# A change to a kernel

A Trainium2 kernel in raw Bass. Each change is traced through the code before it is run; then its result is given, and at the end why.

## The inputs

The reference program's inputs, by name, type and shape:

~~~text
L0_attn_x: float32 [4, 512, 128]
L0_attn_mask: int32 [4, 128]
L0_attn_Wq: float32 [128, 128]
L0_attn_bq: float32 [128]
L0_attn_Wk: float32 [128, 128]
L0_attn_bk: float32 [128]
L0_attn_Wv: float32 [128, 128]
L0_attn_bv: float32 [128]
L0_attn_Wo: float32 [128, 128]
L0_attn_bo: float32 [128]
L0_attn_embK: float32 [129, 8]
L0_attn_embV: float32 [129, 8]
L0_ffn_w_gate: float32 [352, 128]
L0_ffn_w_up: float32 [352, 128]
L0_ffn_w_down: float32 [128, 352]
~~~

## The kernel

This version passes the check below. Parts that the changes do not touch are left out, as marked.

~~~python
from contextlib import ExitStack
import concourse.bass as bass
from concourse import mybir
F32 = mybir.dt.float32
BF16 = mybir.dt.bfloat16
U32 = mybir.dt.uint32
ALU = mybir.AluOpType
ACT = mybir.ActivationFunctionType
AX = mybir.AxisListType
B, S, H = 4, 512, 128
NH, DK = 16, 8
MRP = 64
VOCAB = 2 * MRP + 1
F = 352
BLK = 16
P = 128
QT = S // P
UNITS = B * QT
HEADS = UNITS * NH
GRP = 4
GROUPS = HEADS // GRP
PAIRS = [(0, 0), (0, 1), (1, 0), (1, 1), (0, 2), (2, 0)]
ROWS = len(PAIRS) * DK
KCOLS = S + 3 * P
QKCOLS = S + KCOLS
HALF = 2 * P
WIN = 2 * P
AHEAD = 3
LRING = 4
PRING = 2 * NH
BRING = 4
DRING = 2
XT = 3 * P - 1
FCH = [(0, P), (P, P), (2 * P, F - 2 * P)]
LN_EPS = 1e-5
TINY = 1e-12
BELOW_ONE = 1.0 - 2.0 ** -24
ROUND = 0.75 * 2.0 ** 23
EXPONENT = 0x7F800000
BIG = 3.0e38
LAG_EXP, LAG_T, LAG_EV, LAG_PV = 1, 3, 4, 8
UNIT_JOBS = {"xq": 7, "gate": 8, "up": 10, "ht": 30, "down": 32, "pvt": 28, "at": 41, "wo": 47}
BATCH_JOBS = {"xn": 1, "q": 4, "v": 17, "k": 20}
RELV, RELV_SLOTS = 20, 12
RELV_STEPS = 16
W_SLOT = 3
TAIL = 52
SLOTS = HEADS - NH + TAIL
def due(n, offset):
    u, o = divmod(n - offset, NH)
    return u if o == 0 and 0 <= u < UNITS else None
def due_batch(n, offset):
    b, o = divmod(n - offset, QT * NH)
    return b + 1 if o == 0 and 0 <= b < B - 1 else None
def plan_jobs():
    jobs = [("wqk", -1), ("xn", 0), ("q", 0), ("k", 0), ("v", 0)]
    for n in range(SLOTS):
        if 0 <= n - W_SLOT < 3:
            jobs.append(("wffn", n - W_SLOT))
        jobs += [(name, due(n, at)) for name, at in UNIT_JOBS.items() if due(n, at) is not None]
        jobs += [(name, due_batch(n, at)) for name, at in BATCH_JOBS.items() if due_batch(n, at) is not None]
    return {job: i for i, job in enumerate(jobs)}
def build(nc, x, Wq, bq, Wk, bk, Wv, bv, Wo, bo, embK, embV, w_gate, w_up, w_down, out):
    JOB = plan_jobs()
    x_u = x.rearrange("b (t p) h -> (b t) p h", p=P)
    out_u = out.rearrange("b (t p) h -> (b t) p h", p=P)
    with ExitStack() as ctx:
        def sb(name, shape, dt=F32):
            return ctx.enter_context(nc.sbuf_tensor(name, shape, dt))
        def bank(name):
            return ctx.enter_context(nc.psum_tensor(name, [P, 512], F32))
        def sem(name):
            return ctx.enter_context(nc.semaphore(name))
        d_parts = nc.dram_tensor("d_parts", (2, 3, P, QKCOLS), BF16).ap()
        d_skew = nc.dram_tensor("d_skew", (BRING, GRP, P, WIN), F32).ap()
        d_embv = nc.dram_tensor("d_embv", (XT, DK), F32).ap()
        d_ends = nc.dram_tensor("d_ends", (2, NH, DK), F32).ap()
        d_table = nc.dram_tensor("d_table", (len(PAIRS), DK, P), BF16).ap()
# ... lines 79 to 81 left out
        own_row = sb("own_row", [P, GRP])
        wT = sb("wT", [P, 4, P])
        gate_up_w = sb("gate_up_w", [P, 2, F])
        down_w = sb("down_w", [P, 3, P])
        rel_k = sb("rel_k", [2 * ROWS, P], BF16)
        rel_vl = sb("rel_vl", [P, P * DK])
        rel_vr = sb("rel_vr", [P, P * DK])
        ends_col = sb("ends_col", [P, 2])
        bias_col = sb("bias_col", [P, 4])
        v_bias = sb("v_bias", [P, 3, P])
        bo_row = sb("bo_row", [P, P])
        eps = sb("eps", [P, 1])
        xn = sb("xn", [P, UNITS, P])
        xnT = sb("xnT", [P, S + MRP])
        qk32 = sb("qk32", [P, QKCOLS])
        qk_parts = sb("qk_parts", [P, 3, QKCOLS], BF16)
        q_st = sb("q_st", [2 * ROWS, 2, NH, HALF], BF16)
        k_st = sb("k_st", [2 * ROWS, 2, NH // 2, KCOLS], BF16)
        vv = sb("vv", [P, 2, 7, NH, DK + 1])
        d_rows = sb("d_rows", [P, DRING, GRP, P])
        steps = sb("steps", [P, GRP, P])
        win = sb("win", [P, BRING, GRP, WIN])
        lrow = sb("lrow", [P, LRING, S])
        mins = sb("mins", [P, 8, 4])
        pT = sb("pT", [P, PRING, QT, P])
        amax = sb("amax", [P, 2, F // BLK])
        qscale = sb("qscale", [P, 2, F // BLK])
        qrecip = sb("qrecip", [P, 2, F // BLK])
        t_a = sb("t_a", [P, F])
        t_b = sb("t_b", [P, F])
        xq = sb("xq", [P, P])
        xqT = sb("xqT", [P, P])
        f_e = sb("f_e", [P, F])
        f_g = sb("f_g", [P, F])
        hq = sb("hq", [P, F])
        hqT = sb("hqT", [P, 3, P])
        ffn_e = sb("ffn_e", [P, P])
        ffn_f = sb("ffn_f", [P, P])
        ffn_gate = sb("ffn_gate", [P, 2, P])
        pv_sb = sb("pv_sb", [P, 512])
        pv_q = sb("pv_q", [P, NH, DK])
        rinv = sb("rinv", [P, NH])
        relT = sb("relT", [P, NH, GRP, DK])
        att = sb("att", [P, P])
        attT = sb("attT", [P, P])
        x_end = sb("x_end", [P, P])
        y_end = sb("y_end", [P, 2, P])
        spare = pT[:, NH:PRING, :, :].rearrange("p a b c -> p (a b c)")
        WC = 6 * P + F
        w_in = spare[:, 0:WC]
        w_t = spare[:, WC:2 * WC]
        w_m = spare[:, 2 * WC:3 * WC]
        w_att = spare[:, 3 * WC:3 * WC + 4 * P].rearrange("p (a b) -> p a b", b=P)
        xs = spare[:, 4 * WC:4 * WC + UNITS * P].rearrange("p (u h) -> p u h", h=P)
        WB = WC // BLK
        at = 3 * WC + 4 * P
        w_amax = spare[:, at:at + WB]
        w_scale = spare[:, at + WB:at + 2 * WB]
        w_recip = spare[:, at + 2 * WB:at + 3 * WB]
        stats = spare[:, 4 * WC + UNITS * P:4 * WC + UNITS * P + 6 * UNITS].rearrange("p (u s) -> p u s", s=6)
        at = 4 * WC + UNITS * P + 6 * UNITS
        ends_v = spare[:, at:at + 2 * P].rearrange("p (e c) -> p e c", e=2)
        own_src = spare[:, at + 2 * P:at + 3 * P].rearrange("p (a b) -> p a b", b=32)
        et = spare[0:DK, at + 3 * P:at + 3 * P + VOCAB]
        et_d = spare[0:DK, at + 5 * P:at + 6 * P]
        at = at + 6 * P
        et_parts = spare[0:DK, at:at + 3 * P].bitcast(BF16).rearrange("d (a r) -> d a r", a=len(PAIRS))
        at = at + 3 * P
        mv = spare[:, at:at + 2 * UNITS].rearrange("p (u s) -> p u s", s=2)
        rstd = spare[:, at + 2 * UNITS:at + 4 * UNITS].rearrange("p (s u) -> p s u", s=2)
        assert at + 4 * UNITS <= NH * QT * P
        p_s = [bank(f"p_s{i}") for i in range(2)]
        p_t = [bank(f"p_t{i}") for i in range(2)]
        p_r = bank("p_r")
        p_pv = bank("p_pv")
        p_rv = bank("p_rv")
        p_m = bank("p_m")
# ... lines 159 to 209 left out
        t_t = sem("probs_transposed")
        a_t = sem("probs_copied")
        t_pv = sem("pv_group_done")
        t_rv = sem("rel_values_done")
        m_full = sem("job_written")
        m_free = sem("job_read")
        v_q = [sem("quant_x_vector_steps"), sem("quant_h_vector_steps")]
        g_q = [sem("quant_x_pool_steps"), sem("quant_h_pool_steps")]
        v_f = sem("silu_reciprocals")
        g_f = sem("silu_times_up")
        v_o = sem("output_silu_reciprocals")
        g_o = sem("output_gates")
        v_pv = sem("pv_copied")
        v_rel = sem("rel_values_transposed")
        g_att = sem("attention_steps")
        g_end = sem("end_steps")
        quant = [(xq[:, :], xqT[:, :], xq[:, :], P), (t_a[:, :], t_b[:, :], hq[:, :], F)]
        def job_full(eng, name, i):
            eng.wait_ge(m_full, JOB[(name, i)] + 1)
        def job_free(eng, name, i):
            if JOB[(name, i)]:
                eng.wait_ge(m_free, JOB[(name, i)])
        def window_pieces(qt):
            if qt == 0:
                return [(P, None, 320), (0, P, P), (448, MRP, MRP)]
            if qt == QT - 1:
                return [(0, None, 256), (448, None, 64), (256, 0, 192)]
            if qt == 1:
                return [(256, None, 256), (0, 0, 256)]
            return [(0, None, 2), (128, 0, 256)]
        pieces = [len(window_pieces(qt)) for qt in range(QT)]
        def acc_before(n):
            u, h = divmod(n, NH)
            return sum(pieces[v % QT] for v in range(u)) * NH + h * pieces[u % QT]
        def rel_needs(eng, n_group):
            hb = n_group * GRP // (2 * NH)
            eng.wait_ge(s_ql[hb % 2], 16 * 12 * (hb // 2 + 1))
        block = ctx.enter_context(nc.Block())
        @block.sync
        def _(sp):
# ... lines 250 to 274 left out
            def zero_background(i):
                sp.dma_start(d_skew[i].rearrange("g p c -> p g c"),
                             zeros[:, :].unsqueeze(1).to_broadcast([P, GRP, WIN])).then_inc(s_z, 16)
# ... lines 278 to 280 left out
            def write_q_parts(b):
                sp.wait_ge(vg_sub, 4 * b + 2)
                sp.wait_ge(a_cast, 2 * b + 2)
                if b >= 2:
                    sp.wait_ge(s_ql[0], 16 * 12 * (b - 1))
                    sp.wait_ge(s_ql[1], 16 * 12 * (b - 1))
                sp.dma_start(d_parts[b % 2].rearrange("a p c -> p a c")[:, :, 0:S],
                             qk_parts[:, :, 0:S]).then_inc(s_pq[b % 2], 16)
            def write_k_parts(b):
                sp.wait_ge(vg_sub, 4 * b + 4)
                sp.wait_ge(v_cast, 2 * b + 2)
                if b >= 2:
                    sp.wait_ge(s_kl[b % 2], 16 * 12 * (b // 2))
                sp.dma_start(d_parts[b % 2].rearrange("a p c -> p a c")[:, :, S:QKCOLS],
                             qk_parts[:, :, S:QKCOLS]).then_inc(s_pk[b % 2], 16)
            def load_k(b, i):
                if i == 0:
                    sp.wait_ge(s_pk[b % 2], 16 * (b // 2 + 1))
                    if b >= 2:
                        sp.wait_ge(t_s, NH * QT * (b - 1))
                e, g = divmod(i, len(PAIRS))
                r0, a = e * ROWS + g * DK, PAIRS[g][1]
                src = d_parts[b % 2, a].rearrange("(m e d) c -> e d m c", e=2, d=DK)[e, :, :, S:QKCOLS]
                sp.dma_start(k_st[r0:r0 + DK, b % 2, :, :], src).then_inc(s_kl[b % 2], 16)
            def load_q(hb, i):
                b = hb // 2
                if i == 0:
                    sp.wait_ge(s_pq[b % 2], 16 * (b // 2 + 1))
                    sp.wait_ge(g_qz, 1 if hb == 0 else 2)
                    if hb >= 2:
                        sp.wait_ge(t_s, 2 * NH * (hb - 1))
                e, g = divmod(i, len(PAIRS))
                r0, a = e * ROWS + g * DK, PAIRS[g][0]
                c0 = HALF * (hb % 2)
                src = d_parts[b % 2, a].rearrange("(m e d) c -> e d m c", e=2, d=DK)[e, :, :, c0:c0 + HALF]
                sp.dma_start(q_st[r0:r0 + DK, hb % 2, e::2, :], src).then_inc(s_ql[hb % 2], 16)
            def write_d(g):
                sp.wait_ge(g_d, 2 * (g + 1))
                if g < BRING:
                    sp.wait_ge(s_z, 16 * (g + 1))
                if g >= BRING:
                    sp.wait_ge(s_br[g % BRING], 16 * (g // BRING))
                dst = bass.AP(d_skew.tensor, d_skew.offset + (g % BRING) * GRP * P * WIN,
                              [[WIN + 1, P], [P * WIN, GRP], [1, P]])
                sp.dma_start(dst, d_rows[:, g % DRING, :, :]).then_inc(s_dw[g % BRING], 16)
            def load_window(g):
                sp.wait_ge(s_dw[g % BRING], 16 * (g // BRING + 1))
                if g >= BRING:
                    sp.wait_ge(v_l, GRP * (g - BRING + 1))
                sp.dma_start(win[:, g % BRING, :, :], d_skew[g % BRING].rearrange("g p c -> p g c"))\
                  .then_inc(s_br[g % BRING], 16)
# ... lines 332 to 338 left out
            for i in range(12):
                load_k(0, i)
            for g in range(AHEAD):
                write_d(g)
                if g + 1 < BRING:
# ... lines 344 to 352 left out
            for n in range(SLOTS):
                g = n // GRP + AHEAD
                if n % GRP == 2 and AHEAD < g <= GROUPS:
                    write_d(g - 1)
                if n % GRP == 0 and AHEAD + 1 < g <= GROUPS + 1:
                    load_window(g - 2)
                if due_batch(n, 12):
# ... lines 360 to 383 left out
        def _(pool):
# ... lines 385 to 403 left out
            def finish_weights():
                pool.wait_ge(v_w, 7)
                pool.tensor_tensor(w_t, w_t, w_m, ALU.subtract).then_inc(g_w, 1)
                pool.wait_ge(g_w, 1)
                pool.tensor_tensor(w_t.rearrange("p (b k) -> p b k", k=BLK), w_t.rearrange("p (b k) -> p b k", k=BLK),
                                   w_scale.unsqueeze(2).to_broadcast([P, WB, BLK]), ALU.mult).then_inc(g_w, 1)
            def split_first(b, name):
                cast, step, lo, hi = (a_cast, 0, 0, S) if name == "q" else (v_cast, 2, S, QKCOLS)
                pool.wait_ge(cast, 2 * b + 1)
                pool.tensor_tensor(qk32[:, lo:hi], qk32[:, lo:hi], qk_parts[:, 0, lo:hi], ALU.subtract).then_inc(vg_sub, 1)
            def split_second(b, name):
                cast, step, lo, hi = (a_cast, 0, 0, S) if name == "q" else (v_cast, 2, S, QKCOLS)
                pool.wait_ge(vg_sub, 4 * b + step + 1)
                pool.wait_ge(cast, 2 * b + 2)
                pool.tensor_tensor(qk_parts[:, 2, lo:hi], qk32[:, lo:hi], qk_parts[:, 1, lo:hi], ALU.subtract)\
                    .then_inc(vg_sub, 1)
            def quant_t(kind, u, src):
                t, _, _, width = quant[kind]
                nb = width // BLK
                pool.wait_ge(v_q[kind], 6 * u + 3)
                if u:
                    pool.wait_ge(g_q[kind], 3 * u)
                    if kind == 0:
                        pool.wait_ge(m_full, JOB[("xq", u - 1)] + 1)
                pool.tensor_tensor(t.rearrange("p (b k) -> p b k", k=BLK), src.rearrange("p (b k) -> p b k", k=BLK),
                                   qrecip[:, kind, 0:nb].unsqueeze(2).to_broadcast([P, nb, BLK]), ALU.mult)\
                    .then_inc(g_q[kind], 1)
            def finish_quant(kind, u):
                t, m, dst, width = quant[kind]
                nb = width // BLK
                pool.wait_ge(v_q[kind], 6 * (u + 1))
                if u and kind == 1:
                    pool.wait_ge(m_full, JOB[("ht", u - 1)] + 1)
                pool.tensor_tensor(t, t, m, ALU.subtract).then_inc(g_q[kind], 1)
                pool.wait_ge(g_q[kind], 3 * u + 2)
                pool.tensor_tensor(dst.rearrange("p (b k) -> p b k", k=BLK), t.rearrange("p (b k) -> p b k", k=BLK),
                                   qscale[:, kind, 0:nb].unsqueeze(2).to_broadcast([P, nb, BLK]), ALU.mult)\
                    .then_inc(g_q[kind], 1)
            def d_rows_of(g):
                pool.wait_ge(a_r, g + 1)
                if g:
                    pool.wait_ge(g_d, 2 * g)
                rows = d_rows[:, g % DRING, :, :]
                pool.tensor_tensor(steps[:, :, :], band[:, :].unsqueeze(1).to_broadcast([P, GRP, P]),
                                   rows[:, :, 0:1].to_broadcast([P, GRP, P]), ALU.mult).then_inc(g_d, 1)
                pool.wait_ge(g_d, 2 * g + 1)
                pool.tensor_tensor(rows, rows, steps[:, :, :], ALU.add).then_inc(g_d, 1)
            pool.wait_ge(g_band, 3)
            for g in range(AHEAD):
                d_rows_of(g)
            finish_weights()
            for n in range(SLOTS):
                if n % GRP == 1 and AHEAD <= n // GRP + AHEAD - 1 < GROUPS:
                    d_rows_of(n // GRP + AHEAD - 1)
                u = due(n, 3)
                if u is not None:
                    quant_t(0, u, xn[:, u, :])
                u = due(n, 6)
                if u is not None:
                    finish_quant(0, u)
                u = due(n, 13)
                if u is not None:
                    pool.wait_ge(v_f, 4 * u + 4)
                    pool.wait_ge(m_free, JOB[("up", u)] + 1)
                    pool.tensor_tensor(f_g[:, :], f_g[:, :], f_e[:, :], ALU.mult).then_inc(g_f, 1)
                u = due(n, 16)
                if u is not None:
                    quant_t(1, u, f_g[:, :])
                u = due(n, 20)
                if u is not None:
                    finish_quant(1, u)
                u = due(n, 42)
                if u is not None:
                    pool.wait_ge(v_o, 2 * u + 2)
                    if u >= 2:
                        pool.wait_ge(g_end, 2 * (u - 1))
                    pool.tensor_tensor(ffn_gate[:, u % 2, :], ffn_f[:, :], ffn_e[:, :], ALU.mult).then_inc(g_o, 1)
                v = due(n, 38)
                if v is not None:
                    pool.wait_ge(v_rel, v + 1)
                    if v == 0:
                        pool.wait_ge(v_const, 3)
                    pool.wait_ge(m_free, JOB[("pvt", v)] + 1)
                    own = own_row[:, :].unsqueeze(1).unsqueeze(3).to_broadcast([P, NH, GRP, DK])
                    pool.tensor_tensor(relT[:, :, :, :], relT[:, :, :, :], own, ALU.mult).then_inc(g_att, 1)
                    for i in range(GRP):
                        pool.wait_ge(g_att, 6 * v + 1 + i)
                        pool.tensor_tensor(pv_q[:, :, :], pv_q[:, :, :], relT[:, :, i, :], ALU.add).then_inc(g_att, 1)
                    pool.wait_ge(g_att, 6 * v + 5)
                    if v:
                        pool.wait_ge(m_full, JOB[("at", v - 1)] + 1)
                    pool.tensor_tensor(att[:, :].rearrange("p (h d) -> p h d", d=DK), pv_q[:, :, :],
                                       rinv[:, :].unsqueeze(2).to_broadcast([P, NH, DK]), ALU.mult).then_inc(g_att, 1)
                v = due(n, 49)
                if v is not None:
                    y = y_end[:, v % 2, :]
                    pool.wait_ge(m_free, JOB[("wo", v)] + 1)
                    pool.wait_ge(g_o, v + 1)
                    pool.tensor_tensor(y, y, ffn_gate[:, v % 2, :], ALU.mult).then_inc(g_end, 1)
                    pool.wait_ge(g_end, 2 * v + 1)
                    pool.wait_ge(s_xe, 16 * (v + 1))
                    pool.tensor_tensor(y, y, x_end[:, :], ALU.add).then_inc(g_end, 1)
                b = due_batch(n, BATCH_JOBS["q"] + 3)
                if b:
                    split_first(b, "q")
                b = due_batch(n, BATCH_JOBS["q"] + 7)
# ... lines 510 to 518 left out
        def _(act):
# ... lines 520 to 524 left out
            def copy_xnT(b):
                if b:
                    act.wait_ge(m_full, JOB[("v", b - 1)] + 1)
                    act.wait_ge(m_full, JOB[("k", b - 1)] + 1)
                job_full(act, "xn", b)
                act.activation(xnT[:, 0:S], p_m[:, :], ACT.Copy)
                act.activation(xnT[:, S:S + MRP], p_m[:, 0:MRP], ACT.Copy).then_inc(m_free, 1)
            def copy_q(b):
                if b:
                    act.wait_ge(vg_sub, 4 * b - 2)
                else:
                    act.wait_ge(s_bias, 16 * 2)
                job_full(act, "q", b)
                act.activation(qk32[:, 0:S], p_m[:, :], ACT.Identity, bias=bias_col[:, 0:1]).then_inc(m_free, 1)
            def copy_k(b):
                job_full(act, "k", b)
                if b:
                    act.wait_ge(vg_sub, 4 * b)
                else:
                    act.wait_ge(v_kb, 1)
                act.activation(qk32[:, S:S + 448], p_m[:, MRP:S], ACT.Identity, bias=bias_col[:, 3:4])
                act.activation(qk32[:, S + 448:2 * S], p_m[:, 0:MRP], ACT.Identity, bias=bias_col[:, 2:3])
                act.activation(qk32[:, 2 * S:QKCOLS], p_m[:, MRP:448], ACT.Identity, bias=bias_col[:, 2:3])\
                   .then_inc(m_free, 1)
            def cast_first(b):
                act.wait_ge(m_free, JOB[("q", b)] + 1)
                if b:
                    act.wait_ge(s_pq[(b - 1) % 2], 16 * ((b - 1) // 2 + 1))
                act.activation(qk_parts[:, 0, 0:S], qk32[:, 0:S], ACT.Copy).then_inc(a_cast, 1)
            def cast_second(b):
                act.wait_ge(vg_sub, 4 * b + 1)
                act.activation(qk_parts[:, 1, 0:S], qk32[:, 0:S], ACT.Copy).then_inc(a_cast, 1)
            def probs(n):
                act.wait_ge(v_l, n + 1)
                act.activation(lrow[:, n % LRING, :], lrow[:, n % LRING, :], ACT.Exp, bias=mins[:, n % 8, 3:4],
                               scale=-1.0).then_inc(a_p, 1)
            def copy_probs(n):
                act.wait_ge(t_t, n + 1)
                if n >= PRING:
                    act.wait_ge(t_pv, 2 * ((n - PRING) // GRP + 1))
                    act.wait_ge(t_rv, RELV_STEPS * ((n - PRING) // NH + 1))
                act.activation(pT[:, n % PRING, :, :].rearrange("p a b -> p (a b)"), p_t[n % 2][:, :], ACT.Copy)\
                   .then_inc(a_t, 1)
            def copy_rel(g):
                act.wait_ge(t_r, 2 * (g + 1))
                if g >= DRING:
                    act.wait_ge(s_dw[(g - DRING) % BRING], 16 * ((g - DRING) // BRING + 1))
                act.activation(d_rows[:, g % DRING, :, :].rearrange("p a b -> p (a b)"), p_r[:, :], ACT.Copy)\
                   .then_inc(a_r, 1)
            copy_xnT(0)
            copy_q(0)
            cast_first(0)
            cast_second(0)
            copy_k(0)
            act.wait_ge(v_ln, 9)
            act.activation(rstd[:, 0, QT:UNITS], mv[:, QT:UNITS, 1], ACT.Sqrt, bias=eps[:, 0:1]).then_inc(a_ln, 1)
            for g in range(AHEAD):
                copy_rel(g)
            def copy_weights(k):
                job_full(act, "wffn", k)
                if k < 2:
                    act.activation(gate_up_w[:, k, :], p_m[:, 0:F], ACT.Copy).then_inc(m_free, 1)
                else:
                    act.activation(down_w[:, 0:2, :].rearrange("p a b -> p (a b)"), p_m[:, 0:2 * P], ACT.Copy)
                    act.activation(down_w[0:96, 2, :], p_m[0:96, 2 * P:3 * P], ACT.Copy).then_inc(m_free, 1)
            for n in range(SLOTS):
                if 0 <= n - 1 - W_SLOT < 3:
                    copy_weights(n - 1 - W_SLOT)
                u = due(n, UNIT_JOBS["xq"] + 1)
                if u is not None:
                    job_full(act, "xq", u)
                    act.wait_ge(g_q[0], 3 * (u + 1))
                    act.activation(xqT[:, :], p_m[:, 0:P], ACT.Copy).then_inc(m_free, 1)
                u = due(n, UNIT_JOBS["gate"] + 1)
                if u is not None:
                    job_full(act, "gate", u)
                    if u:
                        act.wait_ge(g_q[1], 3 * u - 2)
                    act.activation(f_e[:, :], p_m[:, 0:F], ACT.Exp, scale=-1.0)
                    act.activation(f_g[:, :], p_m[:, 0:F], ACT.Copy).then_inc(m_free, 1)
                u = due(n, UNIT_JOBS["ht"] + 1)
                if u is not None:
                    job_full(act, "ht", u)
                    act.activation(hqT[:, 0:2, :].rearrange("p a b -> p (a b)"), p_m[:, 0:2 * P], ACT.Copy)
                    act.activation(hqT[0:96, 2, :], p_m[0:96, 2 * P:3 * P], ACT.Copy).then_inc(m_free, 1)
                u = due(n, UNIT_JOBS["down"] + 1)
                if u is not None:
                    job_full(act, "down", u)
                    if u:
                        act.wait_ge(g_o, u)
                    act.activation(ffn_e[:, :], p_m[:, 0:P], ACT.Exp, scale=-1.0)
                    act.activation(ffn_f[:, :], p_m[:, 0:P], ACT.Copy).then_inc(m_free, 1)
                b = due_batch(n, BATCH_JOBS["xn"] + 1)
                if b:
                    copy_xnT(b)
                b = due_batch(n, BATCH_JOBS["q"] + 1)
                if b:
                    copy_q(b)
                    cast_first(b)
                b = due_batch(n, BATCH_JOBS["q"] + 1 + 5)
                if b:
                    cast_second(b)
                b = due_batch(n, BATCH_JOBS["k"] + 1)
                if b:
                    copy_k(b)
                v = due(n, UNIT_JOBS["at"] + 1)
                if v is not None:
                    job_full(act, "at", v)
                    act.activation(attT[:, :], p_m[:, 0:P], ACT.Copy).then_inc(m_free, 1)
                if LAG_EXP <= n < HEADS + LAG_EXP:
                    probs(n - LAG_EXP)
                if LAG_EV <= n < HEADS + LAG_EV:
                    copy_probs(n - LAG_EV)
                if n % GRP == 0 and AHEAD <= n // GRP + AHEAD - 1 < GROUPS:
                    copy_rel(n // GRP + AHEAD - 1)
        @block.vector
        def _(dve):
            dve.memset(p_pv[:, :], 0.0).then_inc(v_const, 1)
            dve.memset(eps[:, :], LN_EPS).then_inc(v_const, 1)
            def ln_statistics(u0, u1, done):
                for u in range(u0, u1):
                    last = dve.bn_stats(stats[:, u, :], xs[:, u, :])
                last.then_inc(v_ln, 1)
                dve.wait_ge(v_ln, done + 1)
                for u in range(u0, u1):
                    last = dve.bn_aggr(mv[:, u, :], stats[:, u, :])
                last.then_inc(v_ln, 1)
            def ln_normalise(u0, u1, part, done):
                dve.wait_ge(a_ln, part)
                dve.reciprocal(rstd[:, 1, u0:u1], rstd[:, 0, u0:u1]).then_inc(v_ln, 1)
                dve.wait_ge(v_ln, done + 1)
                for u in range(u0, u1):
                    dve.tensor_scalar(xn[:, u, :], xs[:, u, :], mv[:, u, 0:1], rstd[:, 1, u:u + 1],
                                      ALU.subtract, ALU.mult).then_inc(v_ln, 1)
            dve.wait_ge(s_x[0], 16)
            ln_statistics(0, QT, 0)
            ln_normalise(0, QT, 1, 2)
            dve.wait_ge(s_end, 16)
            dve.wait_ge(s_bias, 16 * 2)
            dve.tensor_scalar(bias_col[:, 2:4], ends_col[:, :], bias_col[:, 1:2], None, ALU.add).then_inc(v_kb, 1)
            dve.wait_ge(s_et, 16)
            dve.tensor_scalar(et_d[:, :], et[:, 0:P], et[:, P:P + 1], None, ALU.subtract).then_inc(v_et, 1)
            dve.wait_ge(v_et, 1)
# ... lines 668 to 688 left out
            def cast_k_first(b):
                dve.wait_ge(m_free, JOB[("k", b)] + 1)
                if b:
                    dve.wait_ge(s_pk[(b - 1) % 2], 16 * ((b - 1) // 2 + 1))
                dve.tensor_copy(qk_parts[:, 0, S:QKCOLS], qk32[:, S:QKCOLS]).then_inc(v_cast, 1)
            def cast_k_second(b):
                dve.wait_ge(vg_sub, 4 * b + 3)
                dve.tensor_copy(qk_parts[:, 1, S:QKCOLS], qk32[:, S:QKCOLS]).then_inc(v_cast, 1)
# ... lines 697 to 708 left out
            def write_values(b):
                job_full(dve, "v", b)
                if b == 0:
                    dve.wait_ge(g_ones, 1)
                    dve.wait_ge(v_vb, 1)
                else:
                    dve.wait_ge(t_pv, 2 * GRP * QT * (b - 1))
                v4 = p_m[:, :].rearrange("p (t h d) -> p t h d", t=QT, d=DK)
                for t in range(QT - 1):
                    for e in range(2):
                        dve.tensor_tensor(vv[:, b % 2, 3 * e + t, :, 0:DK], v4[:, t],
                                          v_bias[:, e, :].rearrange("p (h d) -> p h d", d=DK), ALU.add)
                dve.tensor_tensor(vv[:, b % 2, 6, :, 0:DK], v4[:, QT - 1],
                                  v_bias[:, 2, :].rearrange("p (h d) -> p h d", d=DK), ALU.add)\
                   .then_inc(m_free, 1)
            def partial_rows(n):
                g, j = divmod(n, GRP)
                dve.wait_ge(t_s, n + 1)
                if j == 0:
                    dve.wait_ge(s_br[g % BRING], 16 * (g // BRING + 1))
                if n >= LRING:
                    dve.wait_ge(t_t, n - LRING + 1)
                tiles = p_s[n % 2][:, :].rearrange("p (t c) -> p t c", c=P)
                row_tiles = lrow[:, n % LRING, :].rearrange("p (t c) -> p t c", c=P)
                for i, (c, w, size) in enumerate(window_pieces(n // NH % QT)):
                    if size == 2:
                        src, dst = tiles[:, 0:QT:QT - 1, :], row_tiles[:, 0:QT:QT - 1, :]
                        rel = zeros[:, 0:2 * P].rearrange("p (t c) -> p t c", c=P)
                    else:
                        src, dst = p_s[n % 2][:, c:c + size], lrow[:, n % LRING, c:c + size]
                        rel = zeros[:, 0:1].to_broadcast([P, size]) if w is None else win[:, g % BRING, j, w:w + size]
                    dve.tensor_tensor_reduce(dst, src, rel, -1.0, BIG, ALU.add, ALU.min, mins[:, n % 8, i:i + 1])\
                       .then_inc(v_acc, 1)
            def row_minimum(n):
                dve.wait_ge(v_acc, acc_before(n + 1))
                dve.tensor_reduce(mins[:, n % 8, 3:4], mins[:, n % 8, 0:pieces[n // NH % QT]], AX.X, ALU.min)\
                   .then_inc(v_l, 1)
            def quant_max(kind, u, src):
                width = quant[kind][3]
                dve.tensor_reduce(amax[:, kind, 0:width // BLK], src.rearrange("p (b k) -> p b k", k=BLK), AX.X, ALU.max,
                                  apply_absolute_value=True).then_inc(v_q[kind], 1)
            def quant_scale(kind, u):
                nb = quant[kind][3] // BLK
                dve.wait_ge(v_q[kind], 6 * u + 1)
                if u:
                    dve.wait_ge(g_q[kind], 3 * u)
                dve.tensor_scalar(qscale[:, kind, 0:nb], amax[:, kind, 0:nb], 1.0 / 6.0, TINY, ALU.mult, ALU.max)\
                   .then_inc(v_q[kind], 1)
            def quant_recip(kind, u):
                nb = quant[kind][3] // BLK
                dve.wait_ge(v_q[kind], 6 * u + 2)
                dve.reciprocal(qrecip[:, kind, 0:nb], qscale[:, kind, 0:nb]).then_inc(v_q[kind], 1)
            def quant_exponent(kind, u):
                t, m, _, _ = quant[kind]
                dve.wait_ge(g_q[kind], 3 * u + 1)
                if kind == 0 and u:
                    dve.wait_ge(m_full, JOB[("up", u - 1)] + 1)
                dve.tensor_scalar(m.bitcast(U32), t.bitcast(U32), EXPONENT, None, ALU.bitwise_and).then_inc(v_q[kind], 1)
            def quant_m(kind, u):
                m = quant[kind][1]
                dve.wait_ge(v_q[kind], 6 * u + 4)
                dve.tensor_scalar(m, m, 1.0, ROUND, ALU.max, ALU.mult).then_inc(v_q[kind], 1)
            def quant_round(kind, u):
                t, m, _, _ = quant[kind]
                dve.wait_ge(v_q[kind], 6 * u + 5)
                dve.scalar_tensor_tensor(out=t, in0=t, scalar=BELOW_ONE, in1=m, op0=ALU.mult, op1=ALU.add)\
                   .then_inc(v_q[kind], 1)
# ... lines 776 to 796 left out
            for n in range(SLOTS):
                if n < HEADS:
                    partial_rows(n)
                u = due(n, 2)
# ... lines 801 to 815 left out
                if u is not None:
                    dve.wait_ge(m_free, JOB[("gate", u)] + 1)
                    dve.tensor_scalar(f_e[:, :], f_e[:, :], 1.0, None, ALU.add).then_inc(v_f, 1)
                u = due(n, 34)
                if u is not None:
                    dve.wait_ge(m_free, JOB[("down", u)] + 1)
                    dve.tensor_scalar(ffn_e[:, :], ffn_e[:, :], 1.0, None, ALU.add).then_inc(v_o, 1)
                v = due(n, UNIT_JOBS["wo"] + 1)
                if v is not None:
                    job_full(dve, "wo", v)
                    if v == 0:
                        dve.wait_ge(s_bo, 16)
                    if v >= 2:
                        dve.wait_ge(s_out[v % 2], 16 * (v // 2))
                    dve.tensor_tensor(y_end[:, v % 2, :], p_m[:, 0:P], bo_row[:, :], ALU.add).then_inc(m_free, 1)
                if n < HEADS:
                    row_minimum(n)
                for e, tab in enumerate((rel_vl, rel_vr)):
# ... lines 834 to 847 left out
                for i in range(3):
                    u = due(n, 10 + i)
                    if u is not None:
                        dve.wait_ge(v_f, 4 * u + 1)
                        third = f_e[:, i * F // 3:(i + 1) * F // 3]
                        dve.reciprocal(third, third).then_inc(v_f, 1)
                u = due(n, 11)
                if u is not None:
                    job_full(dve, "up", u)
                    dve.tensor_tensor(f_g[:, :], f_g[:, :], p_m[:, 0:F], ALU.mult).then_inc(m_free, 1)
                u = due(n, 14)
                if u is not None:
                    dve.wait_ge(g_f, u + 1)
                    quant_max(1, u, f_g[:, :])
                u = due(n, 15)
                if u is not None:
                    quant_recip(1, u)
                u = due(n, 17)
                if u is not None:
                    quant_m(1, u)
                u = due(n, 19)
                if u is not None:
                    quant_round(1, u)
                u = due(n, 40)
                if u is not None:
                    dve.wait_ge(v_o, 2 * u + 1)
                    dve.reciprocal(ffn_e[:, :], ffn_e[:, :]).then_inc(v_o, 1)
                v = due(n, RELV + RELV_SLOTS)
                if v is not None:
                    dve.wait_ge(t_rv, RELV_STEPS * (v + 1))
                    if v:
                        dve.wait_ge(g_att, 6 * v)
                    dve.transpose(relT[:, :, :, :].rearrange("p h i d -> p (h i d)"), p_rv[:, :]).then_inc(v_rel, 1)
                v = due(n, UNIT_JOBS["pvt"] + 1)
                if v is not None:
                    job_full(dve, "pvt", v)
                    pvt = p_m[:, :].rearrange("p (h d) -> p h d", d=32)
                    if v:
                        dve.wait_ge(g_att, 6 * v)
                    dve.reciprocal(rinv[:, :], pvt[:, :, DK])
                    dve.tensor_copy(pv_q[:, :, :], pvt[:, :, 0:DK]).then_inc(m_free, 1)
                v = due(n, 22)
                if v is not None:
                    dve.wait_ge(t_pv, 2 * GRP * (v + 1))
                    dve.tensor_copy(pv_sb[:, :], p_pv[:, :]).then_inc(v_pv, 1)
                b = due_batch(n, BATCH_JOBS["v"] + 1)
                if b:
                    write_values(b)
                b = due_batch(n, BATCH_JOBS["k"] + 2)
                if b:
                    cast_k_first(b)
                b = due_batch(n, BATCH_JOBS["k"] + 6)
                if b:
                    cast_k_second(b)
        @block.tensor
        def _(pe):
            def turn(dst, src, last=None):
                rows = src.shape[0]
                return pe.transpose(dst, src, ident[0:rows, 0:rows])
            pe.wait_ge(g_ident, 2)
            pe.wait_ge(s_w, 16 * 4)
            for i in range(4):
                last = turn(p_m[:, i * P:(i + 1) * P], w_att[:, i, :])
            last.then_inc(m_full, 1)
            def turn_weights(k):
                if k == 0:
                    pe.wait_ge(g_w, 2)
                job_free(pe, "wffn", k)
                for c, (r0, rn) in enumerate(FCH):
                    if k < 2:
                        last = turn(p_m[:, r0:r0 + rn], w_t[0:rn, (3 * k + c) * P:(3 * k + c + 1) * P])
                    else:
                        last = turn(p_m[0:rn, c * P:(c + 1) * P], w_t[:, 6 * P + r0:6 * P + r0 + rn])
                last.then_inc(m_full, 1)
            def turn_xn(b):
                job_free(pe, "xn", b)
                for t in range(QT):
                    pe.wait_ge(v_ln, QT * b + t + (7 if b else 4))
                    last = turn(p_m[:, t * P:(t + 1) * P], xn[:, QT * b + t, :])
                last.then_inc(m_full, 1)
            def project(name, b, w):
                job_free(pe, name, b)
                pe.matmul(p_m[:, :], wT[:, w, :], xnT[:, 0:S], start=True, stop=True).then_inc(m_full, 1)
            def project_v(b):
                job_free(pe, "v", b)
                for t in range(QT):
                    last = pe.matmul(p_m[:, t * P:(t + 1) * P], xnT[:, MRP + t * P:MRP + (t + 1) * P], wT[:, 2, :],
                                     start=True, stop=True)
                last.then_inc(m_full, 1)
            def stack(n):
                u, h = divmod(n, NH)
                return q_st[:, (u // 2) % 2, h, (u % 2) * P:(u % 2 + 1) * P]
            def rel_scores(g, half):
                if half == 0:
                    if g * GRP % (2 * NH) == 0:
                        rel_needs(pe, g)
                    if g:
                        pe.wait_ge(a_r, g)
                for j in (2 * half, 2 * half + 1):
                    last = pe.matmul(p_r[:, j * P:(j + 1) * P], stack(g * GRP + j), rel_k[:, :], start=True, stop=True)
                last.then_inc(t_r, 1)
            def scores(n):
                u, h = divmod(n, NH)
                b, qt = divmod(u, QT)
                if n % (QT * NH) == 0:
                    pe.wait_ge(s_kl[b % 2], 16 * 12 * (b // 2 + 1))
                if n >= 2:
                    pe.wait_ge(v_acc, acc_before(n - 1))
                left = P * qt
                if left:
                    pe.matmul(p_s[n % 2][:, 0:left], stack(n), k_st[:, b % 2, h // 2, S:S + left], start=True, stop=True)
                pe.matmul(p_s[n % 2][:, left:S], stack(n), k_st[:, b % 2, h // 2, left:S], start=True, stop=True)\
                  .then_inc(t_s, 1)
            def turn_probs(n):
                pe.wait_ge(a_p, n + 1)
                if n >= 2:
                    pe.wait_ge(a_t, n - 1)
                for t in range(QT):
                    last = turn(p_t[n % 2][:, t * P:(t + 1) * P], lrow[:, n % LRING, t * P:(t + 1) * P])
                last.then_inc(t_t, 1)
            def pv(g, half):
                u, gh = divmod(g, GRP)
                b, qt = divmod(u, QT)
                pe.wait_ge(a_t, GRP * (g + 1))
                if gh == 0 and qt == 0:
                    pe.wait_ge(m_free, JOB[("v", b)] + 1)
                if gh == 0 and u:
                    pe.wait_ge(v_pv, u)
                if g == 0:
                    pe.wait_ge(v_const, 1)
                for t in (2 * half, 2 * half + 1):
                    kind = 6 if t == QT - 1 else t if t < qt else 3 + t
                    for j in range(GRP):
                        h = GRP * gh + j
                        last = pe.matmul(p_pv[32 * j:32 * j + DK + 1, gh * P:(gh + 1) * P], vv[:, b % 2, kind, h, :],
                                         pT[:, (g * GRP + j) % PRING, t, :], start=(t == 0), stop=(t == QT - 1))
                last.then_inc(t_pv, 1)
            def rel_values(u, step):
                c8, side = divmod(step, 2)
                qt = u % QT
                s0 = u * NH % PRING
                if step == 0:
                    if u == 0:
                        pe.wait_ge(v_rt, 2)
                    else:
                        pe.wait_ge(v_rel, u)
                tab = (rel_vl, rel_vr)[side]
                tile = (qt - 1 + side) % QT
                lo, hi = 0, P
                if qt == 0 and side == 0:
                    lo = 64
                if qt == QT - 1 and side == 1:
                    hi = 64
                for j in range(GRP):
                    q0 = 32 * j + 4 * c8
                    t0 = (P - 4 - q0) * DK
                    dst = p_rv[32 * j:32 * (j + 1), :].rearrange("p (h q) -> p h q", q=32)[:, :, 4 * c8:4 * c8 + 4]
                    last = pe.matmul(dst, tab[lo:hi, t0:t0 + 4 * DK], pT[lo:hi, s0:s0 + NH, tile, q0:q0 + 4],
                                     start=(side == 0), stop=(side == 1))
                last.then_inc(t_rv, 1)
            turn_xn(0)
            project("q", 0, 0)
            pe.wait_ge(m_free, JOB[("xn", 0)] + 1)
            project("k", 0, 1)
            project_v(0)
            pe.wait_ge(s_etr, 16 * 2)
            for g in range(AHEAD):
                rel_scores(g, 0)
                rel_scores(g, 1)
            for n in range(SLOTS):
                if n < HEADS:
                    if n % GRP >= 2 and n // GRP + AHEAD < GROUPS:
                        rel_scores(n // GRP + AHEAD, n % GRP - 2)
                    scores(n)
                if LAG_T <= n < HEADS + LAG_T:
                    turn_probs(n - LAG_T)
                if n % GRP < 2 and LAG_PV <= n < HEADS + LAG_PV:
                    pv((n - LAG_PV) // GRP, n % GRP)
                for step in range(RELV_STEPS):
                    v = due(n, RELV + step * RELV_SLOTS // RELV_STEPS)
                    if v is not None:
                        rel_values(v, step)
                if 0 <= n - W_SLOT < 3:
                    turn_weights(n - W_SLOT)
                u = due(n, UNIT_JOBS["xq"])
                if u is not None:
                    pe.wait_ge(g_q[0], 3 * (u + 1))
                    job_free(pe, "xq", u)
                    turn(p_m[:, 0:P], xq[:, :]).then_inc(m_full, 1)
                for k, name in enumerate(("gate", "up")):
                    u = due(n, UNIT_JOBS[name])
                    if u is not None:
                        job_free(pe, name, u)
                        pe.matmul(p_m[:, 0:F], xqT[:, :], gate_up_w[:, k, :], start=True, stop=True).then_inc(m_full, 1)
                u = due(n, UNIT_JOBS["ht"])
                if u is not None:
                    pe.wait_ge(g_q[1], 3 * (u + 1))
                    job_free(pe, "ht", u)
                    for c, (r0, rn) in enumerate(FCH):
                        last = turn(p_m[0:rn, c * P:(c + 1) * P], hq[:, r0:r0 + rn])
                    last.then_inc(m_full, 1)
                u = due(n, UNIT_JOBS["down"])
                if u is not None:
                    job_free(pe, "down", u)
                    pe.wait_ge(m_free, JOB[("ht", u)] + 1)
                    for c, (r0, rn) in enumerate(FCH):
                        last = pe.matmul(p_m[:, 0:P], hqT[0:rn, c, :], down_w[0:rn, c, :],
                                         start=(c == 0), stop=(c == 2))
                    last.then_inc(m_full, 1)
                b = due_batch(n, BATCH_JOBS["xn"])
                if b:
# ... lines 1059 to 1066 left out
                if b:
                    project_v(b)
                v = due(n, UNIT_JOBS["pvt"])
                if v is not None:
                    pe.wait_ge(v_pv, v + 1)
                    job_free(pe, "pvt", v)
                    for g in range(GRP):
                        last = turn(p_m[:, g * P:(g + 1) * P], pv_sb[:, g * P:(g + 1) * P])
                    last.then_inc(m_full, 1)
                v = due(n, UNIT_JOBS["at"])
                if v is not None:
                    pe.wait_ge(g_att, 6 * (v + 1))
                    job_free(pe, "at", v)
                    turn(p_m[:, 0:P], att[:, :]).then_inc(m_full, 1)
                v = due(n, UNIT_JOBS["wo"])
                if v is not None:
                    job_free(pe, "wo", v)
                    pe.matmul(p_m[:, 0:P], attT[:, :], wT[:, 3, :], start=True, stop=True).then_inc(m_full, 1)
_INS = ["x", "Wq", "bq", "Wk", "bk", "Wv", "bv", "Wo", "bo", "embK", "embV"]
_FFN = ["w_gate", "w_up", "w_down"]
def kernel(**inputs):
# ... lines 1088 to 1093 left out
    for name in ["L0_attn_" + n for n in _INS] + ["L0_ffn_" + n for n in _FFN]:
        a = _np.ascontiguousarray(inputs[name])
        arrays[f"in_{name}"] = a
        args.append(nc.dram_tensor(f"in_{name}", a.shape, _mybir.dt.from_np(a.dtype), kind="ExternalInput").ap())
    args.append(nc.dram_tensor("out_0", (4, 512, 128), _mybir.dt.float32, kind="ExternalOutput").ap())
# ... lines 1099 to 1102 left out
~~~

## The check

Each version is built for the chip and then run in the instruction-level simulator with its race detector on. The run must end, and the outputs must be finite and agree with the reference within bounds. A version can fail by a data race, a semaphore race, a deadlock, NaN or inf, wrong values, a read of memory that it has not written, or a refusal by the build. The simulator fills memory that was never written with NaN and refuses most reads of bytes that still belong to an earlier tile. The race detector takes semaphore waits and drains, with what follows from them, as order. Queue order serves between TensorE's matmuls and transposes, except in the row-tile case below; on another engine it does not order a compute instruction's write after an earlier compute instruction's read, whatever the distance. It also counts as data races, when nothing orders them, two engines on one PSUM bank and 32-partition quadrant, reads included; two matmuls from different row tiles of one tiling mode into one bank and quadrant; and two Pool instructions in which different Q7 cores both read or both write the same 16 partitions, the cores being counted from each operand's start partition. A wait on an engine's compute instruction covers its earlier compute instructions. Most reads of SBUF or PSUM bytes last written under another tensor's name are refused, padding included.

## Change 1, to the kernel above

~~~diff
--- before.py
+++ after.py
@@ -26,7 +26,7 @@
 HALF = 2 * P
 WIN = 2 * P
 AHEAD = 3
-LRING = 4
+LRING = 6
 PRING = 2 * NH
 BRING = 4
 DRING = 2
@@ -38,10 +38,10 @@
 ROUND = 0.75 * 2.0 ** 23
 EXPONENT = 0x7F800000
 BIG = 3.0e38
-LAG_EXP, LAG_T, LAG_EV, LAG_PV = 1, 3, 4, 8
-UNIT_JOBS = {"xq": 7, "gate": 8, "up": 10, "ht": 30, "down": 32, "pvt": 28, "at": 41, "wo": 47}
+LAG_EXP, LAG_T, LAG_EV, LAG_PV = 1, 4, 5, 10
+UNIT_JOBS = {"xq": 7, "gate": 8, "up": 10, "ht": 22, "down": 32, "pvt": 28, "at": 41, "wo": 47}
 BATCH_JOBS = {"xn": 1, "q": 4, "v": 17, "k": 20}
-RELV, RELV_SLOTS = 20, 12
+RELV, RELV_SLOTS = 21, 12
 RELV_STEPS = 16
 W_SLOT = 3
 TAIL = 52
@@ -107,21 +107,20 @@
         amax = sb("amax", [P, 2, F // BLK])
         qscale = sb("qscale", [P, 2, F // BLK])
         qrecip = sb("qrecip", [P, 2, F // BLK])
-        t_a = sb("t_a", [P, F])
         t_b = sb("t_b", [P, F])
         xq = sb("xq", [P, P])
         xqT = sb("xqT", [P, P])
         f_e = sb("f_e", [P, F])
         f_g = sb("f_g", [P, F])
-        hq = sb("hq", [P, F])
+        t_a, hq = f_g, f_e
         hqT = sb("hqT", [P, 3, P])
         ffn_e = sb("ffn_e", [P, P])
         ffn_f = sb("ffn_f", [P, P])
         ffn_gate = sb("ffn_gate", [P, 2, P])
-        pv_sb = sb("pv_sb", [P, 512])
         pv_q = sb("pv_q", [P, NH, DK])
         rinv = sb("rinv", [P, NH])
         relT = sb("relT", [P, NH, GRP, DK])
+        pv_sb = relT[:, :, :, :].rearrange("p a b c -> p (a b c)")
         att = sb("att", [P, P])
         attT = sb("attT", [P, P])
         x_end = sb("x_end", [P, P])
@@ -432,8 +431,6 @@
                 t, m, dst, width = quant[kind]
                 nb = width // BLK
                 pool.wait_ge(v_q[kind], 6 * (u + 1))
-                if u and kind == 1:
-                    pool.wait_ge(m_full, JOB[("ht", u - 1)] + 1)
                 pool.tensor_tensor(t, t, m, ALU.subtract).then_inc(g_q[kind], 1)
                 pool.wait_ge(g_q[kind], 3 * u + 2)
                 pool.tensor_tensor(dst.rearrange("p (b k) -> p b k", k=BLK), t.rearrange("p (b k) -> p b k", k=BLK),
@@ -478,7 +475,7 @@
                     if u >= 2:
                         pool.wait_ge(g_end, 2 * (u - 1))
                     pool.tensor_tensor(ffn_gate[:, u % 2, :], ffn_f[:, :], ffn_e[:, :], ALU.mult).then_inc(g_o, 1)
-                v = due(n, 38)
+                v = due(n, 36)
                 if v is not None:
                     pool.wait_ge(v_rel, v + 1)
                     if v == 0:
@@ -599,7 +596,7 @@
                 if u is not None:
                     job_full(act, "gate", u)
                     if u:
-                        act.wait_ge(g_q[1], 3 * u - 2)
+                        act.wait_ge(g_q[1], 3 * u)
                     act.activation(f_e[:, :], p_m[:, 0:F], ACT.Exp, scale=-1.0)
                     act.activation(f_g[:, :], p_m[:, 0:F], ACT.Copy).then_inc(m_free, 1)
                 u = due(n, UNIT_JOBS["ht"] + 1)
@@ -635,8 +632,8 @@
                     probs(n - LAG_EXP)
                 if LAG_EV <= n < HEADS + LAG_EV:
                     copy_probs(n - LAG_EV)
-                if n % GRP == 0 and AHEAD <= n // GRP + AHEAD - 1 < GROUPS:
-                    copy_rel(n // GRP + AHEAD - 1)
+                if n % GRP == 3 and n // GRP + AHEAD < GROUPS:
+                    copy_rel(n // GRP + AHEAD)
         @block.vector
         def _(dve):
             dve.memset(p_pv[:, :], 0.0).then_inc(v_const, 1)
@@ -886,10 +883,12 @@
                         dve.wait_ge(g_att, 6 * v)
                     dve.reciprocal(rinv[:, :], pvt[:, :, DK])
                     dve.tensor_copy(pv_q[:, :, :], pvt[:, :, 0:DK]).then_inc(m_free, 1)
-                v = due(n, 22)
+                v = due(n, 24)
                 if v is not None:
                     dve.wait_ge(t_pv, 2 * GRP * (v + 1))
-                    dve.tensor_copy(pv_sb[:, :], p_pv[:, :]).then_inc(v_pv, 1)
+                    if v:
+                        dve.wait_ge(g_att, 6 * v)
+                    dve.tensor_copy(pv_sb, p_pv[:, :]).then_inc(v_pv, 1)
                 b = due_batch(n, BATCH_JOBS["v"] + 1)
                 if b:
                     write_values(b)
@@ -1016,13 +1015,14 @@
                 rel_scores(g, 1)
             for n in range(SLOTS):
                 if n < HEADS:
-                    if n % GRP >= 2 and n // GRP + AHEAD < GROUPS:
-                        rel_scores(n // GRP + AHEAD, n % GRP - 2)
+                    if n % GRP < 2 and n // GRP + AHEAD < GROUPS:
+                        rel_scores(n // GRP + AHEAD, n % GRP)
                     scores(n)
                 if LAG_T <= n < HEADS + LAG_T:
                     turn_probs(n - LAG_T)
-                if n % GRP < 2 and LAG_PV <= n < HEADS + LAG_PV:
-                    pv((n - LAG_PV) // GRP, n % GRP)
+                g, half = divmod(n - LAG_PV, GRP)
+                if 0 <= g < GROUPS and half < 2:
+                    pv(g, half)
                 for step in range(RELV_STEPS):
                     v = due(n, RELV + step * RELV_SLOTS // RELV_STEPS)
                     if v is not None:
~~~

### Trace

1. The diff, in order.
- LRING 4→6: `lrow` slots and the `t_t` wait in `partial_rows`.
- LAG_T 3→4, LAG_EV 4→5, LAG_PV 8→10: `turn_probs`, `copy_probs`, `pv`; `lrow`, `p_t`, `pT`, `p_pv`, `a_t`, `t_t`.
- "ht" 30→22: order of `p_m` jobs. RELV 20→21: `rel_values` slots and the `relT` transpose.
- `t_a` becomes `f_g`, `hq` becomes `f_e`, and `pv_sb` becomes a view of `relT`.
- `finish_quant` loses the "ht" wait. Pool attention moves 38→36.
- ACT "gate" waits `g_q[1] >= 3u` instead of 3u-2.
- `copy_rel` runs at n%4==3. `rel_scores` runs at n%4 in {0,1}.
- The `p_pv` copy moves 22→24 with a `g_att` wait.
- `pv` is placed by divmod(n-10, 4).

2. `lrow` and `mins`. Does the deeper ring lose a reader? `partial_rows(n)` waits `t_t >= n-5`, so `turn_probs(n-6)` has finished before slot n%6 is rewritten. First use is n=6, waiting for 1. `turn_probs(n-6)` is issued in PE slot n-2, so no cycle arises. `mins` has 8 entries: head n+8 rewrites entry n%8 after `t_t >= n+3`, and `turn_probs(n+2)` waited `a_p >= n+3`, so exp(n) has read it. Closed by that `a_p` wait.

3. `p_t`. `turn_probs(n)` waits `a_t >= n-1`, so copy n-2 is complete. `copy_probs(n)` waits `t_t >= n+1`. Both directions are held.

4. `pT` reuse. `copy_probs(32)` runs in ACT slot 37 and waits `t_pv >= 2` and `t_rv >= 16`. `rel_values` of unit 0 occupies slots 21 to 32, so it precedes. No cycle, and reuse is guarded.

5. `p_m` order. Residues mod 16: down 0, ht 6, xq 7, gate 8, at 9, up 10, pvt 12, wo 15; the batch jobs fall on 1 and 4. No new same-slot collision is created. ht(u) at 16u+22 is read by ACT in slot 16u+23 and xq(u+1) on PE waits for that. ACT needs only slot 22 work before it. `hqT` is rewritten at 16u+23 after ht(u), which PE issued after down(u-1) at 16u+16. With `m_full` counted in order, `job_full` closes this.

6. `f_g`/`f_e` aliases. `quant_t(1)` overwrites `f_g` in place after `v_q[1] >= 6u+3`, so the maximum has been read. `finish_quant` writes `hq`=`f_e` after `v_q[1] >= 6(u+1)`; that chain passes `g_f >= u+1`, so Pool's read of `f_e` is over. ACT refills `f_e` and `f_g` for u+1 after `job_full` gate(u+1), which follows ht(u) at 16u+22, and after `g_q[1] >= 3(u+1)`. So the removed wait is replaced by the gate chain: ht(u-1) is done before gate(u) fills `f_e`. Closed.

7. `relT`/`pv_sb`. DVE slot 16v+24 writes it after `g_att >= 6v`; Pool attention v-1 ran in Pool slot 16v+20. PE reads it for pvt at 16v+28. The transpose overwrites it at 16v+33, and DVE already waited `job_full(dve, "pvt", v)` at 16v+29. Pool reads the transpose at 16v+36 after `v_rel >= v+1`. Both sizes are 16·4·8 = 512 columns. Closed.

8. `p_pv`. The last `pv` half of unit v is in PE slot 16v+23; DVE waits `t_pv >= 8(v+1)` at 16v+24; `pv(4(v+1), 0)` at 16v+26 waits `v_pv >= v+1`. Fine. g=63 gets slots 262 and 263, inside SLOTS = 292.

9. The `rel_scores` move. For g=3: PE slots 0 and 1, ACT `copy_rel(3)` slot 3, Pool slot 5, SP `write_d(3)` slot 6. For g=4, PE slot 4 waits `a_r >= 4`, given by ACT slot 3. Last g=63: PE 240/241, ACT 243, Pool 245, SP 246. `copy_rel(g)` waits for `s_dw` of g-2, written by SP in an earlier slot. The SP slots that call `load_q` are left out, so how early they come against PE slot 32k-12 is not judged.

10. Who orders `rel_values` after the copies it reads? Its matmul reads `pT[lo:hi, s0:s0 + NH, tile, q0:q0 + 4]`, all sixteen heads of unit u, so it needs `a_t >= 16u+16`. Its own step 0 waits only `v_rel >= u`, or `v_rt >= 2` for unit 0. Before the change `pv(4u+3, 0)` stood at 16u+20, ahead of `rel_values` in that same slot, with `pe.wait_ge(a_t, GRP * (g + 1))` = 16u+16. Now that `pv` stands at 12+10 = 16u+22, while step 0 stands at 16u+21. The old cover is gone.

11. Does another PE wait replace it? In slot 16u+21, `turn_probs(16u+17)` precedes the steps and waits `a_t >= n-1` = 16u+16. For u=0: slot 21, head 17, `a_t >= 16`. For u=7: slot 133, head 129, `a_t >= 128`. These are exactly sufficient, so units 0 to 14 are ordered.

12. Last trip, u=15: slot 261, which would need `turn_probs(257)`. The guard `LAG_T <= n < HEADS + LAG_T` ends at n=259. There `turn_probs(255)` waits `a_t >= 254`, covering heads 0 to 253 only. `pv(62, 1)` in slot 259 waits `a_t >= 252`. Slot 260 gives g=62, half=2: no `pv`. Slot 261 gives half=3: none. Slots 260 and 261 have residues 4 and 5, with no unit job; batch jobs are past b<3. `v_rel >= 15` comes from DVE slot 16·14+33 = 257 and carries `t_rv` history of unit 14, not ACT's copies of heads 254 and 255.

13. The conflicting accesses: s0 = 240 % 32 = 16, so the read covers ring slots 16 to 31. Step 0, side 0 takes tile 2, columns 0 to 3, partitions 0 to 127. `copy_probs(254)` and `copy_probs(255)` write ring slots 30 and 31 on ACT, the latter after `t_t >= 256`. Steps 0 and 1 both run in slot 261 (step·12//16 = 0). The first wait that would order them, `a_t >= 256` of `pv(63, 0)`, is in slot 262, afterwards. The Trainium skill's overview says engines are independent and meet only through semaphores, so this write and read are unordered on every schedule.

14. Could something else show first? Those bytes held heads 222 and 223, so they are initialised and bear the same tensor name; NaN or an unwritten read is not expected. Space: `lrow` adds 4096 bytes, and `t_a`, `hq`, `pv_sb` release 1408+1408+2048 = 4864, a net saving. No new cycle appeared in the printed waits. The certain fault is the last unit's read of `pT` before its two last copies are ordered, a data race between TensorE and ScalarE. Stale values could follow from it, but the race detector is expected to name the race first.

Verdict before the run: it fails with a data race (chance of passing: 4 in 100).

### Result

The version failed with a data race.

~~~text
RaceCondition: Single-core race (core 0)
READ(pT) without proper synchronization with prior op WRITE(pT) which is Activation instruction #736, but this READ is only synchronized with Activation instructions through #735.
Prior Instruction I-3751 : ACT Activation wait:S[rel_values_done]>=224 out=[dt.float32@pT_set+15360:[[16384, 128], [1, 512]]] in=[dt.float32@p_t0_set:[[512, 128], [1, 512]], 0, 1, 0] func=ActivationFunctionType.Copy  update:S[probs_copied]++1
Current Instruction I-11734 :  PE Matmult wait:S[rel_values_transposed]>=15 out=[dt.float32@p_rv_set:[[512, 32], [32, 16], [1, 4]]] in=[dt.float32@pT_set+8448:[[16384, 128], [512, 16], [1, 4]], dt.float32@rel_vl_set+992:[[1024, 128], [1, 32]]] start_tensor_calc=True stop_tensor_calc=False tile_size=(128, 32) tile_position=(0, 0) 
~~~

## Trying a fix

Steps 10 to 13 found this fault. `Activation instruction #736`, writing at offset 15360 (slot 30) from `p_t0` under `rel_values_done` >= 224, is `copy_probs(254)`; the `Matmult` at 8448 waiting `rel_values_transposed` >= 15 is step 0 of unit 15. It lacks its own `a_t` wait.

~~~diff
--- before.py
+++ after.py
@@ -991,4 +991,5 @@
                     else:
                         pe.wait_ge(v_rel, u)
+                    pe.wait_ge(a_t, NH * (u + 1))
                 tab = (rel_vl, rel_vr)[side]
                 tile = (qt - 1 + side) % QT
~~~

Step 0 of every unit now waits for all sixteen copies it reads, and later steps follow it on the same queue. For unit 15 the count is 256, supplied by ACT slot 260 from `turn_probs(255)` in PE slot 259, so no cycle forms. Earlier units already met this count. The remaining risk is a fault the first race hid, chiefly in the aliases or the left-out SP slots; the printed waits show none. Chance of passing: 88 in 100.

The patched version passed the check.

The passing run confirms that the added wait closes the race and that the count of 256 can be met without a deadlock; the patched version was not run on a chip. The patch cures the fault. It gives up no part of the change: units 0 to 14 already met the same count, and for unit 15 step 0 reads all sixteen copies. The printed lines show no other place to mend.

## Why change 1 failed

The deciding rule comes from the Trainium skill's overview and the check: separate engines are ordered only through semaphores, so every write that a reader on another engine reads must be covered by a wait that comes before the read: its own, an earlier one on its engine, or one in a chain of waits that leads to it. Before the change, `pv(4u+3, 0)` stood ahead of step 0 in the same slot, and its `a_t` wait covered the read, slot 260 for unit 15 included. A chip could read heads 222 and 223 in ring slots 30 and 31, giving wrong relative values; not run.

The trace in hindsight. One detail is too narrow: step 13 gives step 0 only columns 0 to 3, which is its first matmul; with `q0 = 32 * j + 4 * c8` the four matmuls also take columns 32 to 35, 64 to 67 and 96 to 99. This does not touch the cause. Steps 10 to 13 decided it and hold. Step 9 left the `load_q` timing open because its slots are left out; the patched version, which keeps the moved `rel_scores`, settles that for the simulator. Step 14's stale values remain not run.

To carry over. When lags in a software pipeline shift, check each reader that has no wait of its own on the engine that writes its data for which neighbour's wait covered it. Repeat this for the last unit, where the loop guards of those neighbours have ended.
